# Final layer-norm and output stage of the feed-forward block reordered on the Vector engine, with fewer waits

A Trainium2 kernel in raw Bass, reviewed for correctness before it was run.

## The reference

~~~python
import numpy as np
import jax
import jax.numpy as jnp
def _softmax(x, axis=-1):
    return jax.nn.softmax(x, axis=axis)
def _gelu(x):
    return jax.nn.gelu(x, approximate=True)
def _silu(x):
    return jax.nn.silu(x)
def _sigmoid(x):
    return jax.nn.sigmoid(x)
def _layernorm(x, axis=-1, eps=1e-05):
    m = jnp.mean(x, axis=axis, keepdims=True)
    v = jnp.var(x, axis=axis, keepdims=True)
    return (x - m) / jnp.sqrt(v + eps)
def _scatter_add(tgt, idx, src, axis=0):
    return tgt.at[idx].add(src)
def _segment_sum(src, seg, n):
    return jax.ops.segment_sum(src, seg, n)
kernel_name = 'mk_gnn_ffn_d1_gnn_r8_31bff4'
def setup_inputs(seed: int=0):
    np.random.seed(seed)
    _w = jnp.asarray
    def _rec_inputs():
        import jax
        import jax.numpy as jnp
        _gk = jax.random.key(seed)
        x = -0.0003713 + 1 * jax.random.normal(jax.random.fold_in(_gk, 1), (6250, 256), jnp.float32)
        src = jax.random.randint(jax.random.fold_in(_gk, 2), (100000,), 0, 6250, jnp.int32)
        dst = jax.random.randint(jax.random.fold_in(_gk, 3), (100000,), 0, 6250, jnp.int32)
        _o = jnp.argsort(dst, stable=True)
        src = src[_o]
        dst = dst[_o]
        edge_weight = jax.random.uniform(jax.random.fold_in(_gk, 12), (100000,), jnp.float32, 0.0, 1)
        return (x, src, dst, edge_weight)
    x, src, dst, edge_weight = _rec_inputs()
    def _L0_gnn_setup():
        import jax, jax.numpy as jnp
        import numpy as np
        N_NODES = 6250
        N_EDGES = 100000
        F_IN = 256
        F_OUT = 64
        HEADS = 4
        LEAKY_ALPHA = 0.2
        key = jax.random.key(seed)
        ks = jax.random.split(key, 8)
        x = jax.random.normal(ks[0], (N_NODES, F_IN), dtype=jnp.float32)
        W = jax.random.normal(ks[1], (HEADS, F_IN, F_OUT), dtype=jnp.float32) * 0.05
        a_self = jax.random.normal(ks[2], (HEADS, F_OUT), dtype=jnp.float32) * 0.05
        a_neigh = jax.random.normal(ks[3], (HEADS, F_OUT), dtype=jnp.float32) * 0.05
        bias = jnp.zeros((HEADS, F_OUT), dtype=jnp.float32)
        adj_val = jnp.ones((N_EDGES,), dtype=jnp.float32)
        edge_row = jax.random.randint(ks[4], (N_EDGES,), 0, N_NODES, dtype=jnp.int32)
        edge_col = jax.random.randint(ks[5], (N_EDGES,), 0, N_NODES, dtype=jnp.int32)
        return {'x': x, 'W': W, 'a_self': a_self, 'a_neigh': a_neigh, 'bias': bias, 'adj_val': adj_val, 'edge_row': edge_row, 'edge_col': edge_col}
    _L0_gnn_all = _L0_gnn_setup()
    _L0_gnn_in = {k: v for k, v in _L0_gnn_all.items() if k in ('W', 'a_self', 'a_neigh', 'bias')}
    del _L0_gnn_all
    def _L0_ffn_setup():
        import math
        import jax, jax.numpy as jnp
        import numpy as np
        CAPACITY_FACTOR = 1.25
        TOP_K = 2
        LN_EPS = 1e-05
        def _layer_norm(x, gamma, beta):
            mu = jnp.mean(x, axis=-1, keepdims=True)
            var = jnp.var(x, axis=-1, keepdims=True)
            return (x - mu) * jax.lax.rsqrt(var + LN_EPS) * gamma + beta
        key = jax.random.key(seed)
        ks = jax.random.split(key, 4)
        B, S, D, F, E = (8, 512, 256, 512, 8)
        x = jax.random.normal(ks[0], (B, S, D), dtype=jnp.float32)
        Wr = jax.random.normal(ks[1], (D, E), dtype=jnp.float32) / np.sqrt(D)
        br = jnp.zeros((E,), jnp.float32)
        W1 = jax.random.normal(ks[2], (E, D, F), dtype=jnp.float32) / np.sqrt(D)
        b1 = jnp.zeros((E, F), jnp.float32)
        W2 = jax.random.normal(ks[3], (E, F, D), dtype=jnp.float32) / np.sqrt(F)
        b2 = jnp.zeros((E, D), jnp.float32)
        gamma = jnp.ones((D,), jnp.float32)
        beta = jnp.zeros((D,), jnp.float32)
        return {'x': x, 'Wr': Wr, 'br': br, 'W1': W1, 'b1': b1, 'W2': W2, 'b2': b2, 'gamma': gamma, 'beta': beta}
    _L0_ffn_all = _L0_ffn_setup()
    _L0_ffn_in = {k: v for k, v in _L0_ffn_all.items() if k in ('Wr', 'br', 'W1', 'b1', 'W2', 'b2', 'gamma', 'beta')}
    del _L0_ffn_all
    return {'x': x, 'src': src, 'dst': dst, 'edge_weight': edge_weight, 'L0_gnn_W': _L0_gnn_in['W'], 'L0_gnn_a_self': _L0_gnn_in['a_self'], 'L0_gnn_a_neigh': _L0_gnn_in['a_neigh'], 'L0_gnn_bias': _L0_gnn_in['bias'], 'L0_ffn_Wr': _L0_ffn_in['Wr'], 'L0_ffn_br': _L0_ffn_in['br'], 'L0_ffn_W1': _L0_ffn_in['W1'], 'L0_ffn_b1': _L0_ffn_in['b1'], 'L0_ffn_W2': _L0_ffn_in['W2'], 'L0_ffn_b2': _L0_ffn_in['b2'], 'L0_ffn_gamma': _L0_ffn_in['gamma'], 'L0_ffn_beta': _L0_ffn_in['beta']}
def reference(x, src, dst, edge_weight, L0_gnn_W, L0_gnn_a_self, L0_gnn_a_neigh, L0_gnn_bias, L0_ffn_Wr, L0_ffn_br, L0_ffn_W1, L0_ffn_b1, L0_ffn_W2, L0_ffn_b2, L0_ffn_gamma, L0_ffn_beta):
    import jax
    import jax.numpy as jnp
    def _L0_gnn_ref(x, W, a_self, a_neigh, bias, adj_val, edge_row, edge_col):
        import jax, jax.numpy as jnp
        import numpy as np
        N_NODES = 6250
        N_EDGES = 100000
        F_IN = 256
        F_OUT = 64
        HEADS = 4
        LEAKY_ALPHA = 0.2
        N = x.shape[0]
        feats = jnp.einsum('nf,hfo->hno', x, W)
        s_self = jnp.einsum('hno,ho->hn', feats, a_self)
        s_neigh = jnp.einsum('hno,ho->hn', feats, a_neigh)
        z = s_self[:, edge_row] + s_neigh[:, edge_col]
        e = jnp.where(z > 0, z, LEAKY_ALPHA * z) * adj_val[None, :]
        def seg_softmax(e_h):
            m = jax.ops.segment_max(e_h, edge_row, num_segments=N)
            ex = jnp.exp(e_h - m[edge_row])
            s = jax.ops.segment_sum(ex, edge_row, num_segments=N)
            return ex / s[edge_row]
        alpha = jax.vmap(seg_softmax)(e)
        def aggregate(alpha_h, feat_h):
            return jax.ops.segment_sum(alpha_h[:, None] * feat_h[edge_col], edge_row, num_segments=N)
        out = jax.vmap(aggregate)(alpha, feats) + bias[:, None, :]
        out = jnp.transpose(out, (1, 0, 2)).reshape(N, -1)
        return jax.nn.relu(out)
    def _L0_ffn_ref(x, Wr, br, W1, b1, W2, b2, gamma, beta):
        import math
        import jax, jax.numpy as jnp
        import numpy as np
        CAPACITY_FACTOR = 1.25
        TOP_K = 2
        LN_EPS = 1e-05
        def _layer_norm(x, gamma, beta):
            mu = jnp.mean(x, axis=-1, keepdims=True)
            var = jnp.var(x, axis=-1, keepdims=True)
            return (x - mu) * jax.lax.rsqrt(var + LN_EPS) * gamma + beta
        B, S, D = x.shape
        E = Wr.shape[1]
        N = B * S
        K = TOP_K
        logits = jnp.mean(x, axis=1) @ Wr + br
        routing_weights = jax.nn.softmax(logits, axis=-1)
        capacity = float(math.ceil(N * CAPACITY_FACTOR / E))
        expected_loads = routing_weights.sum(axis=0) * (N / B)
        scale = jnp.where(expected_loads > capacity, capacity / expected_loads, 1.0)
        routing_weights = jax.nn.softmax(routing_weights * scale, axis=-1)
        rw_tok = jnp.broadcast_to(routing_weights[:, None, :], (B, S, E)).reshape(N, E)
        top_w, top_i = jax.lax.top_k(rw_tok, K)
        top_w = jax.nn.softmax(top_w, axis=-1)
        xf = x.reshape(N, D)
        h = jax.nn.gelu(jnp.einsum('nd,edf->enf', xf, W1) + b1[:, None, :], approximate=False)
        y = jnp.einsum('enf,efd->end', h, W2) + b2[:, None, :]
        w_dense = jnp.zeros((N, E), x.dtype).at[jnp.arange(N)[:, None], top_i].add(top_w)
        out = jnp.einsum('ne,end->nd', w_dense, y).reshape(B, S, D)
        out = _layer_norm(out + x, gamma, beta)
        return out
    x = x + _L0_gnn_ref(_layernorm(x, axis=-1), L0_gnn_W, L0_gnn_a_self, L0_gnn_a_neigh, L0_gnn_bias, edge_weight, src, dst)
    x = x + _L0_ffn_ref(_layernorm(x, axis=-1)[None], L0_ffn_Wr, L0_ffn_br, L0_ffn_W1, L0_ffn_b1, L0_ffn_W2, L0_ffn_b2, L0_ffn_gamma, L0_ffn_beta)[0]
    return x
_drawn_inputs = setup_inputs
def setup_inputs(seed=0):
    import zlib
    import numpy as np
    out = dict(_drawn_inputs(seed))
    spreads = {'L0_gnn_bias': (0.0, 0.1),
     'L0_ffn_br': (0.0, 0.1),
     'L0_ffn_b1': (0.0, 0.372),
     'L0_ffn_b2': (0.0, 0.1),
     'L0_ffn_gamma': (1.0, 0.2),
     'L0_ffn_beta': (0.0, 0.1)}
    factors = {'edge_weight': 3.907, 'L0_gnn_a_self': 4.987, 'L0_gnn_a_neigh': 3.012, 'L0_ffn_Wr': 8.0}
    for name, (base, spread) in spreads.items():
        noise = np.random.default_rng([zlib.crc32(name.encode()), seed]).standard_normal(out[name].shape)
        drawn = base * np.exp(spread * noise) if base else spread * noise
        out[name] = jnp.asarray(drawn.astype(out[name].dtype))
    for name, factor in factors.items():
        out[name] = (out[name] * factor).astype(out[name].dtype)
    return out
~~~

## The kernel before

This version passed the check below.

Parts that the change does not touch are left out, as marked.

~~~python
from contextlib import ExitStack, contextmanager
import concourse.bass as bass
from concourse import mybir
F32 = mybir.dt.float32
BF16 = mybir.dt.bfloat16
I32 = mybir.dt.int32
U32 = mybir.dt.uint32
ALU = mybir.AluOpType
ACT = mybir.ActivationFunctionType
AX_X = mybir.AxisListType.X
P = 128
N_NODES, D = 6250, 256
N_EDGES = 100000
HEADS, F_OUT = 4, 64
LEAKY_ALPHA = 0.2
EXPERTS, FF = 8, 512
LN_EPS = 1e-05
CAPACITY = float(-(-N_NODES * 5 // (4 * EXPERTS)))
MASKED = -1e30
LEAST = -3e38
FLOOR = -5e29
TILES = -(-N_NODES // P)
PADDED = TILES * P
LAST = N_NODES - (TILES - 1) * P
ROWS = 32
BUCKETS = -(-N_NODES // ROWS)
DIGIT = 16
HIGHS = -(-BUCKETS // DIGIT)
COLS = N_EDGES // P
TAIL = N_EDGES - COLS * P
COLS_PAD = 784
LOT = P // DIGIT
HALF_LOTS = COLS_PAD // LOT // 2
RANK_GROUP = 16
FIRST = 4
MORE = RANK_GROUP // FIRST - 1
assert HALF_LOTS % 7 == 0 and HIGHS * LOT <= P
RANK_PAIRS = COLS // (2 * RANK_GROUP)
RANK_LAST = COLS - RANK_PAIRS * 2 * RANK_GROUP + 1
GROUP = 4
RING = 6
GROUPS = -(-(N_EDGES + BUCKETS * (P - 1)) // (P * GROUP))
HALF = RING // 2 * GROUP
LOOPS = GROUPS // RING
CHUNKS = GROUP * GROUPS
TABLE = HEADS * (F_OUT + 1) + HEADS
SN = HEADS * (F_OUT + 1)
# ... lines 48 to 50 left out
class Link:
    def __init__(self, eng, sem):
        self.eng, self.sem, self.count, self.reg, self.per = eng, sem, 0, None, 0
    def at(self):
        return self.count if self.reg is None else self.reg * self.per + self.count
    def mark(self, ins):
        ins.then_inc(self.sem, 1)
        self.count += 1
        return self.at()
    def wait(self, mark):
        self.eng.wait_ge(self.sem, mark)
    def __call__(self, ins):
        self.wait(self.mark(ins))
    def restart(self):
        self.wait(self.at())
        self.eng.sem_clear(self.sem)
        self.count = 0
    @contextmanager
    def loop(self, reg, times, per):
        first = self.count
        self.reg, self.per = reg, per
# ... lines 72 to 74 left out
def gnn_ffn(nc, x, src, dst, edge_weight, W, a_self, a_neigh, bias, Wr, br, W1, b1, W2, b2, gamma, beta, out,
            table, self_scores, sorted_edges, bucket_list):
    with ExitStack() as ctx:
        def sb(name, shape, dt=F32):
            return ctx.enter_context(nc.sbuf_tensor(name, shape, dt))
        def sem(name):
            return ctx.enter_context(nc.semaphore(name))
        X = sb("X", [P, TILES, D])
# ... lines 83 to 183 left out
        psum = ctx.enter_context(nc.psum_tensor("psum", [P, 8, 512], F32))
# ... lines 185 to 283 left out
        def _(sp):
            head = COLS * P
            for dram, tile in ((src, row_i), (dst, col_i), (edge_weight, wgt)):
                sp.dma_start(tile[:, 0:COLS], dram[0:head].rearrange("(p c) -> p c", p=P)).then_inc(edges_loaded, 16)
            sp.wait_ge(rows_cleared, 1)
            for dram, tile in ((src, row_i), (dst, col_i), (edge_weight, wgt)):
# ... lines 290 to 304 left out
            sp.dma_start(rt[:, 0, :], br.partition_broadcast(P)).then_inc(weights_loaded, 16)
            sp.dma_start(gb_all[:, 0, :], gamma.partition_broadcast(P)).then_inc(weights_loaded, 16)
            sp.dma_start(gb_all[:, 1, :], beta.partition_broadcast(P)).then_inc(weights_loaded, 16)
            with sp.Fori(0, (TILES - 1) // 2) as i:
                for b in range(2):
                    sp.wait_ge(table_built, 2 * i + b + 1)
                    sp.dma_start(table[bass.ds(i * (2 * P) + b * P, P), :], table_rows[:, b, :]).then_inc(table_stored[b], 16)
            sp.wait_ge(table_built, TILES)
            sp.dma_start(table[(TILES - 1) * P:PADDED, :], table_rows[:, 0, :]).then_inc(table_stored[0], 16)
# ... lines 314 to 330 left out
            for e, k in enumerate(ks):
                sp.dma_start(w1[:, e, :, :], W1[bass.ds(k, 1), :, :].rearrange("a (k p) f -> p (a k) f", p=P)
                             ).then_inc(w1_loaded[e], 16)
                sp.dma_start(b1_col[:, e, :], b1[bass.ds(k, 1), :].rearrange("a (k p) -> p (a k)", p=P),
                             allow_slow_non_contiguous=True).then_inc(w1_loaded[e], 16)
            for e, k in enumerate(ks):
                sp.dma_start(w2[:, e, :, :], W2[bass.ds(k, 1), :, :].rearrange("a (k p) d -> p (a k) d", p=P)
# ... lines 338 to 340 left out
            with sp.Fori(0, 6) as i:
                for b in range(2):
                    sp.wait_ge(out_built, 2 * i + b + 1)
                    sp.dma_start(out[bass.ds(i * 1024 + b * 512, 512), :].rearrange("(t p) d -> p t d", p=P),
                                 fin[:, b, :, :]).then_inc(out_stored[b], 16)
            sp.wait_ge(out_built, 13)
            sp.dma_start(out[(TILES - 1) * P:N_NODES, :], fin[0:LAST, 0, 0, :]).then_inc(out_stored[0], 16)
            sp.wait_ge(out_stored[0], 16 * 7)
            sp.wait_ge(out_stored[1], 16 * 6)
# ... lines 350 to 424 left out
        def _(pe):
# ... lines 426 to 443 left out
            pe.wait_ge(hist_masked, 1)
            pe.matmul(bank[1][0:DIGIT, 0:P], same_digit[0:HIGHS * LOT, :], hist[0:HIGHS * LOT, :], start=True, stop=True).then_inc(hist_folded, 1)
            pe.wait_ge(totals_ready, 1)
            pe.matmul(bank[1][0:DIGIT, 128:129], before[0:DIGIT, 0:DIGIT], cnt[:, 3, DIGIT - 1:DIGIT],
                      start=True, stop=True).then_inc(prefix_ready, 1)
            pe.wait_ge(spread_ready, 1)
            pe.matmul(bank[1][:, 256:256 + BUCKETS], ones[0:DIGIT, 0:P], spread[:, 0, 0:BUCKETS],
                      start=True, stop=True).then_inc(base_ready, 1)
            running = [bank[2][:, 0:BUCKETS], bank[5][:, 0:BUCKETS]]
            for r in running:
# ... lines 454 to 552 left out
            for s in range(LOOPS * RING, GROUPS + 3):
                edge_step(s, s % RING)
            def turn_nodes(i, q, tiles):
                b = q % 2
                pe.wait_ge(nodes_built, i + 1)
# ... lines 558 to 591 left out
            def hidden_layer(s, b, n):
                for f in range(8):
# ... lines 594 to 602 left out
                    mm.then_inc(hidden_summed, 1)
            def output_layer(s, b, tiles):
                pe.wait_ge(hidden_ready, 8 * s + 8)
                for t in range(tiles):
# ... lines 607 to 627 left out
        def _(act):
# ... lines 629 to 637 left out
            def stage_records(first, b, n, ranked, to=0):
                act.wait_ge(ranks_ready, ranked)
                at = slice(first, first + n) if isinstance(first, int) else bass.ds(first, n)
                here = staged[:, b, 4 * to:4 * (to + n)]
                act.copy(here.bitcast(F32).rearrange("p (c w) -> p c w", w=4)[:, :, 0:3], rec_f[:, at, 0:3]
# ... lines 643 to 656 left out
            copy_xnT(1, 1)
            with act.Fori(1, RANK_PAIRS) as i:
                for b in range(2):
                    copy_xnT(2 * i + b, b)
# ... lines 661 to 670 left out
            def copy_in_bucket(g, b):
# ... lines 672 to 674 left out
                for c, k in enumerate(buckets_of(act, g)):
                    act.copy(ss_blocks[c * ROWS:(c + 1) * ROWS, b, c * HEADS:(c + 1) * HEADS].unsqueeze(1),
                             ss_rows[c * ROWS:(c + 1) * ROWS, bass.ds(k, 1), :])
                act.wait_ge(in_bucket_turned, g + 1)
                act.copy(in_bucketT[:, b, :], turned_b).then_inc(in_bucketT_copied, 1)
# ... lines 680 to 698 left out
            def stage_indices(s, j):
                first = (j + 4) % RING
                turn = i_act[0] + 1
                for n in range(first, first + RING // 2):
                    act.wait_ge(rows_gathered[n], turn * (16 * GROUP))
                at = slice((s + 4) * GROUP, (s + 4) * GROUP + HALF) if isinstance(s, int) else \
                    bass.ds((s + 4) * GROUP, HALF)
                act.copy(idx[:, first * GROUP:first * GROUP + HALF], slots_f[:, at, 1]).then_inc(indices_staged, 1)
            i_act = [0]
# ... lines 708 to 718 left out
            for s in range(RING):
                edge_step(s, s)
            with act.Fori(1, LOOPS) as i:
                i_act[0] = i
                for j in range(RING):
# ... lines 724 to 728 left out
            def copy_hnT(n, q, t, rows):
                act.wait_ge(xn_turned, n + (TILES + 1))
                tile = slice(t, t + 1) if isinstance(t, int) else bass.ds(t, 1)
                at = slice(t * P, t * P + rows) if isinstance(t, int) else bass.ds(t * P, rows)
                act.activation(hnT[:, 0, at], bank[2 * q][:, 0:rows], ACT.Identity,
                               accum_out=mean_parts[:, 0, tile]).then_inc(xnT_ready, 1)
            copy_hnT(0, 0, TILES - 1, LAST)
            with act.Fori(0, (TILES - 1) // 4) as i:
                for q in range(4):
                    copy_hnT(4 * i + q + 1, (q + 1) % 4, 4 * i + q, P)
# ... lines 739 to 752 left out
            def deviations(s):
                act.wait_ge(var_ready, s + 3)
                act.activation(fin_v[:, 4, :], fin_v[:, 3, :], ACT.Sqrt, bias=eps[:, 0:1]).then_inc(std_ready, 1)
            hidden_layer(0, 0, 512)
            hidden_layer(1, 1, 512)
            deviations(0)
            with act.Fori(1, 6) as i:
                for b in range(2):
                    hidden_layer(2 * i + b, b, 512)
# ... lines 762 to 766 left out
        def _(vec):
# ... lines 768 to 797 left out
            for half in range(2):
                at = slice(half * HALF_LOTS, (half + 1) * HALF_LOTS)
                for d in range(DIGIT):
                    if d < HIGHS:
                        step.mark(vec.tensor_scalar(onehot_hi[:, at, d, :], digit_lots[:, 0, at, :], float(d), None, ALU.is_equal))
                    low_digit = vec.tensor_scalar(onehot_lo[:, at, d, :], digit_lots[:, 1, at, :], float(d), None, ALU.is_equal)
                    if d < DIGIT - 1:
                        step.mark(low_digit)
                step.wait(step.at())
                low_digit.then_inc(digits_ready, 1)
            step(vec.tensor_scalar(digit_i, row_i, 5, None, ALU.arith_shift_right))
# ... lines 809 to 816 left out
            vec.wait_ge(x_loaded, 32)
            with vec.Fori(0, 7) as i:
                for t in range(7):
                    at = bass.ds(i * 7 + t, 1)
                    last = vec.bn_stats(stats[:, at, :].rearrange("p a s -> p (a s)"),
                                        X[:, at, :].rearrange("p a d -> p (a d)"))
                last.then_inc(stats_done, 1)
            vec.wait_ge(stats_done, 7)
            vec.wait_ge(hist_ready, HALF_LOTS // 7)
            counted = slice(0, HIGHS * LOT)
            vec.tensor_tensor(hist[counted, :], bank[0][counted, 0:P], same_lot[counted, :], ALU.mult).then_inc(hist_masked, 1)
            vec.wait_ge(hist_folded, 1)
# ... lines 829 to 831 left out
            step(vec.tensor_scalar(cnt_i[:, 1, :], cnt_i[:, 0, :], 7, None, ALU.arith_shift_right))
            step(vec.tensor_copy(cnt[:, 2, :], cnt_i[:, 1, :]))
            vec.tensor_tensor_scan(cnt[:, 3, :], ones[0:DIGIT, 0:DIGIT], cnt[:, 2, :], 0.0, ALU.mult,
                                   ALU.add).then_inc(totals_ready, 1)
            vec.wait_ge(prefix_ready, 1)
            vec.wait_ge(totals_ready, 1)
            step(vec.tensor_tensor(cnt[:, 4, :], cnt[:, 3, :], cnt[:, 2, :], ALU.subtract))
            step(vec.tensor_copy(cnt[:, 5, 0:1], bank[1][0:DIGIT, 128:129]))
            step(vec.tensor_scalar(cnt[:, 4, :], cnt[:, 4, :], cnt[:, 5, 0:1], None, ALU.add))
            step(vec.tensor_tensor(spread[:, 0, :].rearrange("k (h l) -> k h l", l=DIGIT),
                                   cnt[:, 4, :].unsqueeze(1).broadcast_to([DIGIT, DIGIT, DIGIT]),
                                   ident[0:DIGIT, 0:DIGIT].unsqueeze(2).broadcast_to([DIGIT, DIGIT, DIGIT]), ALU.mult))
            vec.tensor_scalar(spread[:, 1, :], spread[:, 0, :], float(P), None, ALU.mult).then_inc(spread_ready, 1)
            vec.wait_ge(base_ready, 1)
            step(vec.tensor_copy(base[:, :], bank[1][:, 256:256 + BUCKETS]))
            def build_onehot(n, k):
                at = slice(n, n + 1) if isinstance(n, int) else bass.ds(n, 1)
                vec.tensor_scalar(onehot[:, k % RANK_GROUP, :], iota_b[:, 0:BUCKETS], bucket_f[:, at], None,
                                  ALU.is_equal).then_inc(onehot_built, 1)
            def read_rank(n, k):
                at = slice(n, n + 1) if isinstance(n, int) else bass.ds(n, 1)
                if not isinstance(n, int) or n >= 2:
                    vec.wait_ge(ranks_read, n - 1)
                vec.wait_ge(ranks_summed, n + 1)
                vec.scalar_tensor_tensor(scratch[:, k % 2, :], iota_b[:, 0:BUCKETS], bucket_f[:, at],
                                         bank[5 if k % 2 else 2][:, 0:BUCKETS], ALU.is_equal, ALU.mult,
                                         accum_out=pos[:, k:k + 1]).then_inc(ranks_read, 1)
            def place(first, n):
                vec.wait_ge(ranks_read, first + n)
                at = first % RANK_GROUP if isinstance(first, int) else 0
                step(vec.tensor_copy(pos_i[:, 0, 0:n], pos[:, at:at + n]))
                step(vec.tensor_scalar(pos_i[:, 1, 0:n], pos_i[:, 0, 0:n], P - 1, None, ALU.bitwise_and))
                step(vec.tensor_scalar(pos_i[:, 2, 0:n], pos_i[:, 0, 0:n], 7, None, ALU.arith_shift_right))
                at = slice(first, first + n) if isinstance(first, int) else bass.ds(first, n)
                vec.scalar_tensor_tensor(rec_i[:, at, 3], pos_i[:, 1, 0:n], float(CHUNKS), pos_i[:, 2, 0:n],
                                         ALU.mult, ALU.add).then_inc(ranks_ready, 1)
            for n in range(2):
                build_onehot(n, n)
            for g in range(2):
                for k in range(RANK_GROUP):
                    build_onehot(g * RANK_GROUP + k + 2, k + 2)
                    read_rank(g * RANK_GROUP + k, k)
                    if g == 0 and k % FIRST == FIRST - 1:
                        place(k + 1 - FIRST, FIRST)
            place(RANK_GROUP, RANK_GROUP)
            def layer_norm_terms(stats, m, which):
                even, odd = stats[:, :, 0:3], stats[:, :, 3:6]
                step(vec.tensor_tensor(m[:, 0, :], even[:, :, 1], odd[:, :, 1], ALU.add))
                step(vec.tensor_tensor(m[:, 1, :], even[:, :, 1], odd[:, :, 1], ALU.subtract))
                step(vec.tensor_tensor(m[:, 2, :], even[:, :, 2], odd[:, :, 2], ALU.add))
                step(vec.tensor_tensor(m[:, 1, :], m[:, 1, :], m[:, 1, :], ALU.mult))
                step(vec.tensor_scalar(m[:, 1, :], m[:, 1, :], 0.25, None, ALU.mult))
                vec.scalar_tensor_tensor(m[:, 3, :], m[:, 2, :], 1.0 / D, m[:, 1, :], ALU.mult,
                                         ALU.add).then_inc(var_ready, 1)
                vec.wait_ge(std_ready, which)
                step(vec.reciprocal(m[:, 4, :], m[:, 4, :]))
                step(vec.scalar_tensor_tensor(m[:, 5, :], m[:, 0, :], -0.5, m[:, 4, :], ALU.mult, ALU.mult))
            layer_norm_terms(stats, moments, 1)
            def normalize(t, b):
                at = slice(t, t + 1) if isinstance(t, int) else bass.ds(t, 1)
                vec.tensor_scalar(xn[:, b:b + 1, :], X[:, at, :], moments[:, 4, at], moments[:, 5, at],
                                  ALU.mult, ALU.add).then_inc(xn_ready, 1)
            def build_table(n, b):
                vec.wait_ge(feats_ready, n + 1)
                vec.tensor_copy(table_rows[:, b, 0:SN].rearrange("p (h f) -> p h f", h=HEADS)[:, :, 0:F_OUT],
                                bank[3 + b][:, 0:D].rearrange("p (h f) -> p h f", h=HEADS))
                at = slice(n, n + 1) if isinstance(n, int) else bass.ds(n, 1)
                vec.tensor_copy(ss_nodes[:, at, :], bank[3 + b][:, D + HEADS:D + 2 * HEADS].unsqueeze(1))
                vec.tensor_copy(table_rows[:, b, SN:TABLE], bank[3 + b][:, D:D + HEADS]).then_inc(table_built, 1)
            vec.wait_ge(pool_cleared, 1)
            for n in range(2):
                normalize(n, n)
            for n in range(2):
                build_table(n, n)
            vec.memset(sums[:, 0:8, :], 0.0).then_inc(sums_cleared, 1)
            with vec.Fori(1, RANK_PAIRS) as i, step.loop(i - 1, RANK_PAIRS - 1, 6):
                for b in range(2):
                    for k in range(RANK_GROUP):
                        n = i * (2 * RANK_GROUP) + (b * RANK_GROUP + k)
                        build_onehot(n + 2, k + 2)
                        read_rank(n, k)
                        if k == 0:
                            vec.wait_ge(xn_turned, 2 * i + (b - 1))
                            normalize(2 * i + b, b)
                        if k == 12:
                            vec.wait_ge(table_stored[b], i * 16)
                            build_table(2 * i + b, b)
                            vec.tensor_copy(sums[:, bass.ds(i * 8 + b * 4, 4), :],
                                            zeros[:, :].unsqueeze(1).broadcast_to([P, 4, F_OUT + 1])).then_inc(sums_cleared, 1)
                    place(i * (2 * RANK_GROUP) + b * RANK_GROUP, RANK_GROUP)
            for k in range(RANK_LAST):
                if k + 2 < RANK_LAST:
                    build_onehot(2 * RANK_PAIRS * RANK_GROUP + k + 2, k + 2)
                read_rank(2 * RANK_PAIRS * RANK_GROUP + k, k)
            place(2 * RANK_PAIRS * RANK_GROUP, RANK_LAST)
            vec.wait_ge(xn_turned, TILES - 2)
            normalize(TILES - 1, 0)
            vec.wait_ge(table_stored[0], 16 * (TILES // 2))
            build_table(TILES - 1, 0)
            vec.memset(sums[:, BUCKETS - 4:BUCKETS, :], 0.0).then_inc(sums_cleared, 1)
            for j in range(8):
                step(vec.scalar_tensor_tensor(scratch[:, 0, :], base[:, :], chunk_f[:, j:j + 1], ones[:, 0:BUCKETS],
                                              ALU.is_le, ALU.mult, accum_out=bucket_of[:, j:j + 1]))
            vec.tensor_scalar(bucket_of_i[:, :], bucket_of[:, :], -1.0, None, ALU.add).then_inc(buckets_known, 1)
            vec.wait_ge(buckets_loaded, 32)
            later = slice(1, CHUNKS)
            step(vec.tensor_tensor(starts[:, later], bucket_all[:, later], bucket_all[:, 0:CHUNKS - 1], ALU.not_equal))
            step(vec.tensor_scalar(reset[:, later], starts[:, later], -LEAST, LEAST, ALU.mult, ALU.add))
# ... lines 940 to 946 left out
            vec.wait_ge(sums_cleared, 2 * RANK_PAIRS)
            iota_rows = iota_f[:, 0:ROWS].unsqueeze(1).broadcast_to([P, GROUP, ROWS])
            def chunks(g):
                return slice(g * GROUP, (g + 1) * GROUP) if isinstance(g, int) else bass.ds(g * GROUP, GROUP)
            def build_in_bucket(g, b):
                if not isinstance(g, int) or g >= 2:
                    vec.wait_ge(mask_built, g - 1)
                vec.tensor_tensor(in_bucket[:, b, :].rearrange("p (c r) -> p c r", r=ROWS),
                                  slots_f[:, chunks(g), 0:1].broadcast_to([P, GROUP, ROWS]), iota_rows,
                                  ALU.is_equal).then_inc(in_bucket_built, 1)
            def add_part(g, j, c, k):
# ... lines 958 to 962 left out
                else:
                    step.wait(part_settled[0])
                here = sums[:, bass.ds(k, 1), :]
                ins = vec.scalar_tensor_tensor(here, here, shrink[:, j % 3, c:c + 1],
                                               bank[4 + j % 2][:, c * (F_OUT + 1):(c + 1) * (F_OUT + 1)].unsqueeze(1),
# ... lines 968 to 970 left out
                else:
                    part_settled[0] = step.mark(ins)
            part_settled, coming = [0], []
            def edge_step(s, j):
# ... lines 975 to 978 left out
                if there(s):
# ... lines 980 to 982 left out
                    z, lrelu, e = (ez[:, b, n, :].rearrange("p (c h) -> p c h", h=HEADS) for n in range(3))
                    settled = step.mark(vec.tensor_tensor(z, ss_edges.rearrange("p (c h) -> p c h", h=HEADS),
                                                          rows_ring[:, GROUP * j:GROUP * (j + 1), SN:TABLE], ALU.add))
                add(0)
                if there(s):
                    step.wait(settled)
                    settled = step.mark(vec.scalar_tensor_tensor(lrelu, z, LEAKY_ALPHA, z, ALU.mult, ALU.max))
                add(1)
                if there(s):
                    step.wait(settled)
                    step(vec.tensor_tensor(e, lrelu, slots_f[:, chunks(s), 2:3].broadcast_to([P, GROUP, HEADS]),
                                           ALU.mult))
                    vec.wait_ge(mask_built, s + 1)
                    shape = [P, GROUP, HEADS, ROWS]
                    vec.tensor_tensor(scores[:, b, :].rearrange("p (c h r) -> p c h r", c=GROUP, h=HEADS),
                                      mask[:, b, :].rearrange("p (c r) -> p c r", r=ROWS).unsqueeze(2)
                                      .broadcast_to(shape),
                                      e.unsqueeze(3).broadcast_to(shape), ALU.add).then_inc(scores_built, 1)
                if there(s - 1):
                    m = (j - 1) % RING
                    least, prev, drop = (mx[:, (j - 1) % 3, 4 * n:4 * n + 4] for n in range(3))
                    if m == 0:
                        step.mark(vec.tensor_copy(neg_max[:, 0:1], neg_max[:, RING * GROUP:RING * GROUP + 1]))
                    before_it = neg_max[:, GROUP * m:GROUP * (m + 1)]
                    now = neg_max[:, GROUP * m + 1:GROUP * (m + 1) + 1]
                    vec.wait_ge(scores_turned, s)
                    settled = step.mark(vec.tensor_reduce(
                        least, bank[1 - b][:, :].rearrange("p (c e) -> p c e", c=GROUP), AX_X, ALU.max, negate=True))
                add(2)
                if there(s - 1):
                    step.wait(settled)
                    settled = step.mark(vec.tensor_tensor_scan(now, reset[:, chunks(s - 1)], least, before_it[:, 0:1],
                                                               ALU.max, ALU.min))
                add(3)
                if there(s - 1):
                    step.wait(settled)
                    settled = step.mark(vec.tensor_tensor(prev, reset[:, chunks(s - 1)], before_it, ALU.max))
                if there(s + 2):
                    build_in_bucket(s + 2, b)
                if there(s - 1):
                    step.wait(settled)
                    vec.tensor_tensor(drop, now, prev, ALU.subtract).then_inc(max_ready, 1)
                if there(s - 3):
                    coming.append(buckets_of(vec, s - 3))
            i_now = [0]
            for g in range(2):
# ... lines 1029 to 1032 left out
            coming.clear()
            with vec.Fori(1, LOOPS) as i:
                i_now[0] = i
                coming.append(buckets_of(vec, RING * i - 4))
                for j in range(RING):
                    edge_step(RING * i + j, j)
                coming.clear()
                step.restart()
            coming.append(buckets_of(vec, LOOPS * RING - 4))
            for s in range(LOOPS * RING, GROUPS + 4):
                edge_step(s, s % RING)
# ... lines 1044 to 1046 left out
            def scale_nodes(i, q, n=8):
                at = slice(8 * i, 8 * i + n) if isinstance(i, int) else bass.ds(i * 8, n)
                if not isinstance(i, int) or i >= 4:
                    vec.wait_ge(nodes_turned, i - 3)
                vec.tensor_tensor(nodes[:, q, 0:n, :], sums[:, at, 0:F_OUT],
                                  rden[:, at].unsqueeze(2).broadcast_to([P, n, F_OUT]),
                                  ALU.mult).then_inc(nodes_scaled, 1)
            def tile_of(i, t):
                return slice(2 * i + t, 2 * i + t + 1) if isinstance(i, int) else bass.ds(i * 2 + t, 1)
            def add_nodes(i, b, tiles):
                vec.wait_ge(nodes_turned, i + 1)
                for t in range(tiles):
                    here = X[:, tile_of(i, t), :].rearrange("p t (h f) -> p (t h) f", h=HEADS)
                    last = vec.scalar_tensor_tensor(here, psum[:, 4 * b:4 * b + 4, t * F_OUT:(t + 1) * F_OUT], 0.0,
                                                    here, ALU.max, ALU.add)
                last.then_inc(nodes_added, 1)
            def take_stats(i, tiles):
                vec.wait_ge(nodes_added, i + 1)
                for t in range(tiles):
                    last = vec.bn_stats(stats[:, tile_of(i, t), :].rearrange("p a s -> p (a s)"),
                                        X[:, tile_of(i, t), :].rearrange("p a d -> p (a d)"))
                last.then_inc(stats_done, 1)
            for i in range(3):
                scale_nodes(i, i)
            add_nodes(0, 0, 2)
            scale_nodes(3, 3)
            with vec.Fori(0, 5) as i:
                for q in range(4):
                    add_nodes(4 * i + q + 1, (q + 1) % 2, 2)
# ... lines 1076 to 1084 left out
            vec.wait_ge(stats_done, 7 + 25)
            layer_norm_terms(stats, moments, 2)
            def normalize_tokens(t, q):
                at = slice(t, t + 1) if isinstance(t, int) else bass.ds(t, 1)
                vec.tensor_scalar(tokens[:, q:q + 1, :], X[:, at, :], moments[:, 4, at], moments[:, 5, at],
                                  ALU.mult, ALU.add).then_inc(xn_ready, 1)
            def copy_hnT(n, q, t, rows=P):
                vec.wait_ge(xn_turned, n + (TILES + 1))
                tile = slice(t, t + 1) if isinstance(t, int) else bass.ds(t, 1)
                at = slice(t * P, t * P + rows) if isinstance(t, int) else bass.ds(t * P, rows)
                vec.scalar_tensor_tensor(hnT[:, 1, at], bank[2 * q + 1][:, 0:rows], 1.0, ones[:, 0:rows], ALU.mult,
                                         ALU.mult, accum_out=mean_parts[:, 1, tile]).then_inc(xnT_half_ready, 1)
            normalize_tokens(TILES - 1, 0)
            for t in range(3):
                normalize_tokens(t, t + 1)
            copy_hnT(0, 0, TILES - 1, LAST)
            normalize_tokens(3, 0)
            with vec.Fori(0, (TILES - 1) // 4 - 1) as i:
                for q in range(4):
                    copy_hnT(4 * i + q + 1, (q + 1) % 4, 4 * i + q)
                    normalize_tokens(4 * i + q + 4, (q + 1) % 4)
            for n in range(TILES - 4, TILES):
                copy_hnT(n, n % 4, n - 1)
            vec.wait_ge(xn_turned, 2 * TILES)
            vec.wait_ge(xnT_ready, 2 * TILES)
            vec.wait_ge(xnT_half_ready, TILES)
            step(vec.tensor_reduce(mean_col[:, :], mean_parts[:, :, :], AX_X, ALU.add))
            step(vec.tensor_scalar(mean_col[:, :], mean_col[:, :], 1.0 / N_NODES, None, ALU.mult))
            vec.tensor_copy(mean_all[:, :, :], mean_col[:, :].unsqueeze(2).broadcast_to([P, 2, P])).then_inc(mean_spread, 1)
            vec.wait_ge(logits_ready, 1)
            def softmax(k, values, n, result):
                step(vec.tensor_reduce(rt[:, 8, 0:1], values, AX_X, ALU.max))
                vec.tensor_scalar(rt[:, 5 + k, 0:n], values, rt[:, 8, 0:1], None, ALU.subtract).then_inc(exp_in, 1)
                vec.wait_ge(exp_out, k + 1)
                step(vec.tensor_reduce(rt[:, 8, 1:2], rt[:, 2 + k, 0:n], AX_X, ALU.add))
                step(vec.reciprocal(rt[:, 8, 2:3], rt[:, 8, 1:2]))
                step(vec.tensor_scalar(result, rt[:, 2 + k, 0:n], rt[:, 8, 2:3], None, ALU.mult))
            step(vec.tensor_tensor(rt[:, 1, :], bank[6][:, 8:8 + EXPERTS], rt[:, 0, :], ALU.add))
            softmax(0, rt[:, 1, :], EXPERTS, rt[:, 9, :])
            step(vec.tensor_scalar(rt[:, 10, :], rt[:, 9, :], float(N_NODES), CAPACITY, ALU.mult, ALU.max))
            step(vec.reciprocal(rt[:, 11, :], rt[:, 10, :]))
            step(vec.scalar_tensor_tensor(rt[:, 12, :], rt[:, 11, :], CAPACITY, rt[:, 9, :], ALU.mult, ALU.mult))
            softmax(1, rt[:, 12, :], EXPERTS, rt[:, 13, :])
            step(vec.max(rt[:, 14, :], rt[:, 13, :]))
            vec.max_index(top_i[:, :], rt[:, 14, :], rt[:, 13, :]).then_inc(route_known, 1)
            softmax(2, rt[:, 14, 0:2], 2, rt[:, 15, 0:2])
            vec.wait_ge(w2_loaded, 16 * 4)
            for e in range(2):
                step(vec.tensor_scalar(w2[:, e, :, :], w2[:, e, :, :], rt[:, 15, e:e + 1], None, ALU.mult))
            step(vec.tensor_scalar(b2_all[:, 0, :], b2_all[:, 0, :], rt[:, 15, 0:1], None, ALU.mult))
            vec.scalar_tensor_tensor(b2_all[:, 0, :], b2_all[:, 1, :], rt[:, 15, 1:2], b2_all[:, 0, :], ALU.mult,
                                     ALU.add).then_inc(w2_scaled, 1)
            vec.wait_ge(w2_scaled, 1)
            def finish(s, b, tiles, turn):
                if turn is not None:
                    vec.wait_ge(out_stored[b], turn * 16)
                for t in range(tiles):
                    q = s * 4 + t
                    at = slice(q, q + 1) if isinstance(q, int) else bass.ds(q, 1)
                    f = fin[:, b, t:t + 1, :]
                    step(vec.tensor_scalar(f, X[:, at, :], moments[:, 4, at], moments[:, 5, at], ALU.mult, ALU.add))
                    vec.wait_ge(moe_ready, q + 1)
                    vec.tensor_tensor(f, f, bank[4 + t % 2][:, 0:D].unsqueeze(1), ALU.add).then_inc(moe_read, 1)
                    vec.wait_ge(moe_read, q + 1)
                    step(vec.tensor_tensor(f, f, b2_all[:, 0:1, :], ALU.add))
                    step(vec.bn_stats(fin_m[:, t, :], fin[:, b, t, :]))
                layer_norm_terms(fin_m, fin_v, s + 3)
                for t in range(tiles):
                    step(vec.tensor_scalar(fin[:, b, t, :], fin[:, b, t, :], fin_v[:, 4, t:t + 1], fin_v[:, 5, t:t + 1],
                                           ALU.mult, ALU.add))
                f, shape = fin[:, b, 0:tiles, :], [P, tiles, D]
                at = slice(s * 4, s * 4 + tiles) if isinstance(s, int) else bass.ds(s * 4, tiles)
                step(vec.tensor_tensor(f, f, gb_all[:, 0:1, :].broadcast_to(shape), ALU.mult))
                step(vec.tensor_tensor(f, f, gb_all[:, 1:2, :].broadcast_to(shape), ALU.add))
                vec.tensor_tensor(f, f, X[:, at, :], ALU.add).then_inc(out_built, 1)
            step(vec.memset(fin_m[:, :, :], 0.0))
            finish(0, 0, 4, None)
            finish(1, 1, 4, None)
            with vec.Fori(1, 6) as i, step.loop(i - 1, 5, 2 * (4 * 3 + 7 + 4 + 2)):
                for b in range(2):
                    finish(2 * i + b, b, 4, i)
            finish(12, 0, 1, 6)
_INS = ["x", "src", "dst", "edge_weight", "L0_gnn_W", "L0_gnn_a_self", "L0_gnn_a_neigh", "L0_gnn_bias", "L0_ffn_Wr",
        "L0_ffn_br", "L0_ffn_W1", "L0_ffn_b1", "L0_ffn_W2", "L0_ffn_b2", "L0_ffn_gamma", "L0_ffn_beta"]
def kernel(**inputs):
    import numpy as _np
    import concourse.bacc as _bacc
    from concourse import mybir as _mybir
    from concourse.bass_utils import run_bass_kernel_spmd as _run
    nc = _bacc.Bacc("TRN2", target_bir_lowering=False, num_devices=1)
    arrays, args = {}, []
    for name in _INS:
        a = _np.ascontiguousarray(inputs[name])
        arrays[f"in_{name}_dram"] = a
        args.append(nc.dram_tensor(f"in_{name}_dram", a.shape, _mybir.dt.from_np(a.dtype), kind="ExternalInput").ap())
    args.append(nc.dram_tensor("out_0_dram", (N_NODES, D), F32, kind="ExternalOutput").ap())
    for name, shape, dt in (("table", (PADDED, TABLE), F32), ("self_scores", (PADDED, HEADS), F32),
                            ("sorted_edges", (P * CHUNKS, 4), I32), ("bucket_list", (1024,), I32)):
        args.append(nc.dram_tensor(name, shape, dt).ap())
    gnn_ffn(nc, *args)
    r = _run(nc, [arrays], core_ids=[0])
    return r.results[0]["out_0_dram"]
~~~

## The change

The last stage does as much as it can before the expert output arrives. It adds the scaled `b2` to the normalized tokens and folds `beta` into the residual rows of `X` in place. The closing affine then becomes two fused passes per tile: `(f - mean) * gamma`, then `* rstd + (X + beta)`. Chained single waits are replaced by marks that are awaited only where a result is used, so independent Vector instructions can follow one another.

~~~diff
--- before.py
+++ after.py
@@ -873,9 +873,9 @@
                     read_rank(g * RANK_GROUP + k, k)
                     if g == 0 and k % FIRST == FIRST - 1:
                         place(k + 1 - FIRST, FIRST)
             place(RANK_GROUP, RANK_GROUP)
-            def layer_norm_terms(stats, m, which):
+            def layer_norm_terms(stats, m, which, last=False):
                 even, odd = stats[:, :, 0:3], stats[:, :, 3:6]
                 step(vec.tensor_tensor(m[:, 0, :], even[:, :, 1], odd[:, :, 1], ALU.add))
                 step(vec.tensor_tensor(m[:, 1, :], even[:, :, 1], odd[:, :, 1], ALU.subtract))
                 step(vec.tensor_tensor(m[:, 2, :], even[:, :, 2], odd[:, :, 2], ALU.add))
@@ -884,9 +884,12 @@
                 vec.scalar_tensor_tensor(m[:, 3, :], m[:, 2, :], 1.0 / D, m[:, 1, :], ALU.mult,
                                          ALU.add).then_inc(var_ready, 1)
                 vec.wait_ge(std_ready, which)
                 step(vec.reciprocal(m[:, 4, :], m[:, 4, :]))
-                step(vec.scalar_tensor_tensor(m[:, 5, :], m[:, 0, :], -0.5, m[:, 4, :], ALU.mult, ALU.mult))
+                if last:
+                    step(vec.tensor_scalar(m[:, 5, :], m[:, 0, :], -0.5, None, ALU.mult))
+                else:
+                    step(vec.scalar_tensor_tensor(m[:, 5, :], m[:, 0, :], -0.5, m[:, 4, :], ALU.mult, ALU.mult))
             layer_norm_terms(stats, moments, 1)
             def normalize(t, b):
                 at = slice(t, t + 1) if isinstance(t, int) else bass.ds(t, 1)
                 vec.tensor_scalar(xn[:, b:b + 1, :], X[:, at, :], moments[:, 4, at], moments[:, 5, at],
@@ -1137,31 +1140,41 @@
             vec.wait_ge(w2_scaled, 1)
             def finish(s, b, tiles, turn):
                 if turn is not None:
                     vec.wait_ge(out_stored[b], turn * 16)
+                def tile(t):
+                    q = s * 4 + t
+                    return q, (slice(q, q + 1) if isinstance(q, int) else bass.ds(q, 1)), fin[:, b, t:t + 1, :]
                 for t in range(tiles):
-                    q = s * 4 + t
-                    at = slice(q, q + 1) if isinstance(q, int) else bass.ds(q, 1)
-                    f = fin[:, b, t:t + 1, :]
+                    q, at, f = tile(t)
                     step(vec.tensor_scalar(f, X[:, at, :], moments[:, 4, at], moments[:, 5, at], ALU.mult, ALU.add))
+                    step.mark(vec.tensor_tensor(f, f, b2_all[:, 0:1, :], ALU.add))
+                    prepared = step.mark(vec.tensor_tensor(X[:, at, :], X[:, at, :], gb_all[:, 1:2, :], ALU.add))
+                step.wait(prepared)
+                for t in range(tiles):
+                    q, at, f = tile(t)
                     vec.wait_ge(moe_ready, q + 1)
                     vec.tensor_tensor(f, f, bank[4 + t % 2][:, 0:D].unsqueeze(1), ALU.add).then_inc(moe_read, 1)
                     vec.wait_ge(moe_read, q + 1)
-                    step(vec.tensor_tensor(f, f, b2_all[:, 0:1, :], ALU.add))
                     step(vec.bn_stats(fin_m[:, t, :], fin[:, b, t, :]))
-                layer_norm_terms(fin_m, fin_v, s + 3)
+                layer_norm_terms(fin_m, fin_v, s + 3, last=True)
+                centred = []
                 for t in range(tiles):
-                    step(vec.tensor_scalar(fin[:, b, t, :], fin[:, b, t, :], fin_v[:, 4, t:t + 1], fin_v[:, 5, t:t + 1],
-                                           ALU.mult, ALU.add))
-                f, shape = fin[:, b, 0:tiles, :], [P, tiles, D]
-                at = slice(s * 4, s * 4 + tiles) if isinstance(s, int) else bass.ds(s * 4, tiles)
-                step(vec.tensor_tensor(f, f, gb_all[:, 0:1, :].broadcast_to(shape), ALU.mult))
-                step(vec.tensor_tensor(f, f, gb_all[:, 1:2, :].broadcast_to(shape), ALU.add))
-                vec.tensor_tensor(f, f, X[:, at, :], ALU.add).then_inc(out_built, 1)
+                    q, at, f = tile(t)
+                    centred.append(step.mark(vec.scalar_tensor_tensor(f, f, fin_v[:, 5, t:t + 1], gb_all[:, 0:1, :],
+                                                                      ALU.add, ALU.mult)))
+                for t in range(tiles):
+                    q, at, f = tile(t)
+                    step.wait(centred[t])
+                    built = vec.scalar_tensor_tensor(f, f, fin_v[:, 4, t:t + 1], X[:, at, :], ALU.mult, ALU.add)
+                    if t < tiles - 1:
+                        step.mark(built)
+                step.wait(step.at())
+                built.then_inc(out_built, 1)
             step(vec.memset(fin_m[:, :, :], 0.0))
             finish(0, 0, 4, None)
             finish(1, 1, 4, None)
-            with vec.Fori(1, 6) as i, step.loop(i - 1, 5, 2 * (4 * 3 + 7 + 4 + 2)):
+            with vec.Fori(1, 6) as i, step.loop(i - 1, 5, 2 * (4 * 4 + 7 + 4 + 3)):
                 for b in range(2):
                     finish(2 * i + b, b, 4, i)
             finish(12, 0, 1, 6)
 _INS = ["x", "src", "dst", "edge_weight", "L0_gnn_W", "L0_gnn_a_self", "L0_gnn_a_neigh", "L0_gnn_bias", "L0_ffn_Wr",
~~~

## The check

The check is the build for the chip, then a run in the instruction-level simulator with its race detector on. The run must end, and the outputs must be finite and agree with the reference within bounds. The ways it can end:

A. it passes
B. a data race: two accesses to the same memory (SBUF, PSUM or DRAM) that nothing orders, a PSUM bank conflict among them
C. a semaphore race: a wait that different increments can meet, or an increment or clear that is not ordered with a wait and can change what the wait sees
D. deadlock or hang: instructions wait on each other for ever, whether the build finds the cycle, the simulator stops, or the run times out
E. NaN or inf turns up in an output or on the way
F. wrong values: finite, but they differ from the reference by more than the check allows
G. a read of memory that was never written or still holds another tile's data, or an access out of bounds
H. the build refuses the kernel: no space, an operand or instruction that the hardware rules do not allow, or a check of the builder such as low-precision accumulation
I. the chip stops the program with an error

## The review, before the run

Algebra first. `layer_norm_terms(..., last=True)` leaves `m[:, 5]` as `-0.5 * m[:, 0]`. `m[:, 0]` is the sum of the even and odd means, so this is minus the mean. `centred` gives `(f - mean) * gamma`, and `built` gives that times `fin_v[:, 4]` (the reciprocal std) plus `X + beta`. This equals the reference. Adding `b2` before the PSUM term changes only rounding. The two `moments` calls keep the old branch.

**Step counts.** The register-based marks are right only if `per` equals the marks of one trip.
- First tile loop: three marks per tile (tensor_scalar, `b2` add, `X` add), so 12.
- Second tile loop: one `bn_stats` per tile, so 4.
- `layer_norm_terms`: five before the variance and two after, so 7 in either branch.
- `centred`: 4. `built`: 3, since the last tile is not marked.

That is 30 per finish and 60 per trip. `2 * (4 * 4 + 7 + 4 + 3)` is 60.

**Same-engine dependencies.** The Trainium skill's page "VectorE: DVE Perf Modes" says that the pipeline drain does not make a same-engine read-after-write safe, so each pair needs a wait.
- The `b2` add reads `f` after the `step(...)` around the tensor_scalar.
- The in-place `X` add follows the same wait, so the old `X` has been read.
- Each later tile's `step` also covers the earlier marks, and `step.wait(prepared)` closes the last tile before `f` takes the PSUM term.
- `bn_stats` follows `vec.wait_ge(moe_read, q + 1)`.
- `centred[t]` follows the awaited `bn_stats` and the awaited `m[:, 5]`.
- `built` follows `step.wait(centred[t])`.

**Least trusted place: the tail.** `step.wait(step.at())` stands after the last `built`, and `built.then_inc(out_built, 1)` is attached afterwards. SP then stores all four tiles on `out_built` alone. Tiles 0 to 2 are covered only because a later Vector instruction's increment implies that earlier ones have finished. The passing code already relies on this. In `build_table`, only the third copy carries `table_built`, yet SP stores the whole row. The digit loop uses the same late `low_digit.then_inc(digits_ready, 1)` after a wait. The last `built` carries one increment only.

**`fin_v[:, 4]` against ScalarE.** The last `built` reads column 4 without a step wait. ScalarE overwrites it only after `var_ready` reaches the next `s + 3`. A later Vector instruction raises that, so the same ordering holds.

**`X` in place.** Each tile is changed once, in its own finish. The visible earlier readers (`normalize`, `add_nodes`, `bn_stats`, `normalize_tokens`) are Vector instructions well before it. The old code read `X` at the very end, so its storage is still live. No visible code on another engine reads `X` this late.

**`gb_all[:, 1]` read earlier.** `beta` shares `weights_loaded` with `br`. The Vector engine already uses `br` through `rt[:, 0, :]` in routing, and a sound wait on a DMA semaphore whose DMAs are issued with no wait between them, as here, has to be for its total. `b2_all` is ordered by `vec.wait_ge(w2_scaled, 1)`.

**PSUM and handshakes.** `moe_ready`, `moe_read`, `std_ready`, `out_stored` and `out_built` keep their counts and order. The new first loop waits on nothing from PE or ScalarE beyond what was there, so no cycle appears. `bank[4 + t % 2]` is read and released as before.

**Tail call.** In `finish(12, 0, 1, 6)` the `centred` list has one entry and there is no `built` mark, so the final wait is already met. `fin_m` columns 1 to 3 hold finite old statistics.

**Shapes.** `f`, `X[:, at, :]` and `gb_all[:, 0:1, :]` are all [P, 1, D], the scalars are [P, 1], and everything is fp32 in SBUF from partition 0. A dynamic in-place `X` operand already exists in `add_nodes`. Register pressure rises slightly because `tile(t)` is evaluated four times.

Chances: A 91%, B 4%, C 1%, D 1%, E 0.5%, F 1%, G 0.5%, H 1%, I 0%.

Forecast: A.

## The result

The version passed the check.

## Which parts matter

Each of these was run through the same check:

- the change without its part at lines 1149 to 1159 (from `step(vec.tensor_tensor(f, f, b2_all[:, 0:1, :], ALU.add))`) of the kernel before: was refused by the build ("AssertionError: (66, 60) /   line 1193, in kernel: gnn_ffn(nc, *args) /   line 766, in gnn_ffn: @block.vector")

## Why

**The mark count.** `step.loop(i - 1, 5, 2 * (4 * 4 + 7 + 4 + 3))` sets 60 marks per trip.
- The first tile loop makes three marks per tile, so 12.
- `bn_stats` makes 4, and `layer_norm_terms` makes 7 in either branch.
- `centred` makes 4, and `built` makes 3, because the last tile falls outside `if t < tiles - 1`.

That is 30 per `finish` and 60 for the two calls of a trip.

The run with a part left out confirms both the counting and the guard. It puts the old tail behind the new first loop. The count is then 12 + 8 (the `b2` add and `bn_stats`) + 7 + 4 + 2 = 33 per call, 66 per trip. The build reported `AssertionError: (66, 60)`. So this mismatch is refused at build. The old constant came to 50 and should be refused in the same way; that is not run.

That run does not test the values or waits of the new tail, because it stopped before simulation. By reading, its old tail would also have added `b2` and `beta` a second time.

**The prepared tile.** In the first loop each `step(...)` waits for every mark so far, so the next tile's `step` closes the previous tile's two adds. The adds of the last tile are closed by `step.wait(prepared)`. With four tiles, the step around tile 0's `bn_stats` would also close them before tile 3 is used. `finish(12, 0, 1, 6)` has one tile and no such help. Without that line its PSUM add would read `f` with no wait on the `b2` add (not run).

**The fused affine.** `centred` reads `f` after an awaited `bn_stats` and reads `m[:, 5]` after its own step. `built` reads `f` after `step.wait(centred[t])`. The reciprocal in `fin_v[:, 4]` was awaited earlier. The value is `(f - mean) * gamma * rstd + (X + beta)`, which is the reference. It needs `m[:, 5]` to be minus the mean, without the reciprocal factor, so `last=True` must be passed here and not in the two `moments` calls. Swapping the branches would give finite wrong values (not run).

**`X` in place.** Each tile gets `beta` once, after the step that read the old `X` for normalization. `built` is its only later reader in the visible code. A second visit to the same tile would add `beta` twice; the ranges 0, 1, 2 to 11 and 12 do not overlap.

**The store.** The last `built` carries `out_built`, and SP then stores every tile of the half. Tiles 0 to 2 have their own marks, but SP does not wait on those. In the instruction stream `step.wait(step.at())` comes after the last `built`, so it does not hold that instruction's increment back. What covers the first three tiles is that a later Vector instruction's increment stands for the earlier ones. `build_table` relied on the same thing in the version that passed, and the race detector accepted it again.

**What is not settled.** No run isolates `step.wait(prepared)`, the waits on `centred[t]` or the final wait. No timing is shown, so the speed gain is not known.

## On a chip

The Trainium skill's pages say that the Vector queue is strict FIFO and that attached increments fire on completion, but they do not state that one instruction's increment proves earlier writes have landed, which the `out_built` store needs for tiles 0 to 2. The simulator accepted that order; nothing shown tests it on a chip.

## The review in hindsight

The forecast was right, and the step that a run bears on was the count: "That is 30 per finish and 60 per trip." The left-out run bears it out, since the same method applied to the old tail gives 66, the number in the assertion.

The review also chose the right place to distrust. It saw that the late `step.wait(step.at())` does not guard the store, and it answered the doubt, as far as the check goes, with `build_table`, where the increment on the last copy also has to cover the first copy into the stored row, in code that had passed.

One detail was coarser than it could be. It says `step.wait(prepared)` "closes the last tile before `f` takes the PSUM term". With four tiles the step around tile 0's `bn_stats` would do that too, so the line is needed by the one-tile call. The tail-call paragraph does not mention this. The conclusion is unaffected.

## What to carry to other kernels

When waits are thinned out in a loop whose semaphore values come from a per-trip constant, recount every mark, including those inside helpers and those skipped on a last element. The left-out run shows this kernel's build refusing a mismatch, but that guard checks only the total, not whether each read has its wait. The skill's Vector page says that the pipeline drain does not make a same-engine read-after-write safe, so pair each read with a wait, and do it again for the shortest call, where other iterations cannot cover for a missing wait.
